# A change to a kernel

A Trainium2 kernel in raw Bass. Each change is traced through the code before it is run; then its result is given, and at the end why.

## The inputs

From the reference program:

~~~python
kernel_name = 'mk_conv_seq_d2_conv_nhwc64_0f0246'
~~~

The reference program's inputs, by name, type and shape:

~~~text
x: float32 [8, 256, 256, 64]
L0_conv_qkv_w: float32 [192, 64]
L0_conv_qkv_b: float32 [192]
L0_conv_proj_w: float32 [64, 64]
L0_conv_proj_b: float32 [64]
L0_conv_logit_scale: float32 [4, 1, 1]
L0_conv_cpb_w1: float32 [512, 2]
L0_conv_cpb_b1: float32 [512]
L0_conv_cpb_w2: float32 [4, 512]
L0_conv_norm1_g: float32 [64]
L0_conv_norm1_b: float32 [64]
L0_conv_norm2_g: float32 [64]
L0_conv_norm2_b: float32 [64]
L0_conv_fc1_w: float32 [256, 64]
L0_conv_fc1_b: float32 [256]
L0_conv_fc2_w: float32 [64, 256]
L0_conv_fc2_b: float32 [64]
L1_conv_w_real: float32 [64, 128, 128]
L1_conv_w_imag: float32 [64, 128, 128]
~~~

## The kernel

This version passes the check below. Parts that the changes do not touch are left out, as marked.

~~~python
from collections import namedtuple
from contextlib import ExitStack
import numpy as np
import concourse.bass as bass
from concourse import mybir
F32 = mybir.dt.float32
ALU = mybir.AluOpType
ACT = mybir.ActivationFunctionType
AX = mybir.AxisListType
P = 128
C = 64
HEADS, HD = 4, 16
WIN = 4
HID = 256
ROWS = 16
CPS = 8
# ... lines 17 to 22 stand in the diff
MODES = 128
T = 256
Group = namedtuple("Group", "s off")
def shape_constants():
    ax = np.arange(-(WIN - 1), WIN, dtype=np.float32)
# ... lines 28 to 49 left out
    amp = np.where(m == 0, 1.0, 2.0)[:, None] / T
    cr, ci = amp * np.cos(ang), -amp * np.sin(ang)
    dft = np.concatenate([fr, fi, -fi, fr], axis=1)
    inverse = np.concatenate([cr, ci], axis=1)
    average = np.concatenate([ma.T[:P], ma.T[P:]], axis=1)
# ... lines 55 to 61 stand in the diff
    NS = B * H // ROWS
    G = NS * GPS
    BL1, NCH = out.shape[0], C
    HALF = W // 2
    GC = HALF // GPS
    xr = x.rearrange("b h w c -> (b h) w c")
    yr = y.rearrange("b h c w -> (b h) c w")
    with ExitStack() as ctx:
        def sb(name, cols):
            return ctx.enter_context(nc.sbuf_tensor(name, [P, cols], F32))
        def sem(name):
            return ctx.enter_context(nc.semaphore(name))
        ps = ctx.enter_context(nc.psum_tensor("ps", [P, 8, 512], F32))
        arena = sb("arena", 2 * T * C)
        used = [0]
        def carve(cols):
            a = used[0]
            used[0] += cols
            assert used[0] <= 2 * T * C
            return arena[:, a:a + cols]
        ident = carve(P)
        wqkv = carve(2 * 3 * C).rearrange("p (a n) -> p a n", a=2)
        wproj = carve(C)
# ... lines 85 to 94 stand in the diff
        cb1 = carve(4)
        cw2 = carve(4 * HEADS).rearrange("p (k h) -> p k h", k=4)
        hid = carve(4 * RELS).rearrange("p (k r) -> p k r", k=4)
# ... lines 98 to 111 stand in the diff
        oT = carve(SLOTS * P).rearrange("p (s g n) -> p s g n", s=SLOTS, g=4)
        nd, nsq = [carve(SC) for _ in range(2)], [carve(SC) for _ in range(2)]
        lsum, lssq, lrt, lrs = ([carve(SLOTS) for _ in range(2)] for _ in range(4))
        x1 = [carve(SC) for _ in range(2)]
        x1o2 = [carve(SC) for _ in range(2)]
        x1T = carve(PAIRS * P)
        hT = carve(2 * 2 * 512).rearrange("p (a k n) -> p a k n", a=2, k=2)
        h2 = carve(SC)
        yo = carve(SC)
        ystripe = carve(ROWS * HALF).rearrange("p (r q n) -> p r q n", r=ROWS, q=GPS)
# ... lines 122 to 125 left out
        amat = [sb(f"amat{i}", 512) for i in range(NB)]
        xch = [sb(f"xch{i}", 512) for i in range(NB)]
        orow = arena[:, :].rearrange("p (k n c) -> p k n c", k=2, c=C)
        att = ps[:, 0:4, :]
        S = att[:, :, 0:256].rearrange("p h (s m) -> p h s m", m=32)
# ... lines 131 to 137 stand in the diff
        squared, summed = sem("squared"), sem("summed")
        rooted, factor = sem("rooted"), sem("factor")
        qk_norm, v_put, xo_put = sem("qk_norm"), sem("v_put"), sem("xo_put")
        qkT_ps, qkT_sb = sem("qkT_ps"), sem("qkT_sb")
        S_ps, biased, maxed, shifted = sem("S_ps"), sem("biased"), sem("maxed"), sem("shifted")
        exped, prob_sum, probs, probT_sb = sem("exped"), sem("prob_sum"), sem("probs"), sem("probT_sb")
        pv_ps, oT_sb, proj_ps = sem("pv_ps"), sem("oT_sb"), sem("proj_ps")
        ln1_d, ln1_sq, ln1_ss, ln1_rt, ln1_n = (sem(f"ln1_{n}") for n in ("d", "sq", "ss", "rt", "n"))
        ln2_d, ln2_sq, ln2_ss, ln2_rt, ln2_n = (sem(f"ln2_{n}") for n in ("d", "sq", "ss", "rt", "n"))
        x1_sb, x1T_ps, x1T_sb = sem("x1_sb"), sem("x1T_ps"), sem("x1T_sb")
        fc1_ps, gelued, fc2_ps = sem("fc1_ps"), sem("gelued"), sem("fc2_ps")
        y_sb, yT_ps, yT_sb, y_out = sem("y_sb"), sem("yT_ps"), sem("yT_sb"), sem("y_out")
        w_in = [sem("w_in0"), sem("w_in1")]
        v_ps, v_sb, m_ps, m_sb = sem("v_ps"), sem("v_sb"), sem("m_ps"), sem("m_sb")
        m_out = [sem(f"m_out{i}") for i in range(NB)]
        ch_in = [sem(f"ch_in{i}") for i in range(NB)]
        o_ps, o_act, o_dve, rows_out = sem("o_ps"), sem("o_act"), sem("o_dve"), sem("rows_out")
        def there(g):
            return not isinstance(g.s, int) or 0 <= g.s * GPS + g.off < G
        def need(eng, s, per, g, n):
            if there(g):
                eng.wait_ge(s, g.s * (GPS * per) + (g.off * per + n))
        def over_groups(eng, step):
            for k in range(GPS):
                step(0, k)
            if NS > 1:
# ... lines 164 to 178 stand in the diff
            n = [0]
# ... lines 180 to 186 stand in the diff
            for h in range(HEADS):
                const(wproj[32 * h:32 * h + HD, :], proj_wt[h * HD:h * HD + HD, :])
            const(wproj[HD:HD + 1, :], proj_b)
# ... lines 190 to 197 stand in the diff
            const(cw1[0:2, :], cpb_w1t)
            const(cco[0:2, :], coords)
            const(cb1, cpb_b1)
            const(cw2, cpb_w2t.rearrange("(k p) h -> p k h", k=4))
            const(dftm[:, :], dft)
# ... lines 203 to 205 left out
            def mix_loads(c2, j, first):
                if not first:
                    sp.wait_ge(v_ps, c2 * 2 + (j - 1))
                sp.dma_start(wri[j][:, 0:P], w_real[bass.ds(c2 * 2 + j, 1)].rearrange("a m k -> (a m) k")).then_inc(w_in[j], 16)
                sp.dma_start(wri[j][:, P:2 * P], w_imag[bass.ds(c2 * 2 + j, 1)].rearrange("a m k -> (a m) k")).then_inc(w_in[j], 16)
            def mix_store(c2, j):
                sp.wait_ge(m_sb, c2 * 2 + j + 1)
                sp.dma_start(mix[bass.ds(c2 * 2 + j, 1)].rearrange("a p n -> (a p) n"), amat[j][:, :]).then_inc(m_out[j], 16)
# ... lines 214 to 222 left out
            def load_x(g):
                par = g.off % 2
# ... lines 225 to 227 left out
                src = xr[bass.ds(g.s * ROWS, ROWS)] if g.off < GPS else xr[bass.ds((g.s + 1) * ROWS, ROWS)]
                for sl in range(SLOTS):
                    c0 = (sl % 2) * HALF + q * GC + (sl // 2) * CPS
                    sp.dma_start(xin[par][:, sl, :], src[:, c0:c0 + CPS, :]).then_inc(x_in[par], 16)
            def store_y(s):
                need(sp, yT_sb, 1, Group(s, GPS - 1), 1)
                for a in range(2):
                    sp.dma_start(
                        yr[bass.ds(s * ROWS, ROWS), :, a * HALF:(a + 1) * HALF].rearrange("r c n -> c r n"),
                        ystripe[a * C:(a + 1) * C].rearrange("p r q n -> p r (q n)")).then_inc(y_out, 16)
            load_x(Group(0, 0))
            load_x(Group(0, 1))
            def step(s, k):
# ... lines 241 to 247 stand in the diff
            if NS > 2:
                with sp.Fori(1, NS - 1) as s:
                    for k in range(GPS):
                        step(s, k)
# ... lines 252 to 259 stand in the diff
            def channel_in(b, cq, j, before):
                if before is not None:
                    sp.wait_ge(o_ps, before)
                c = cq * NB + j
                sp.dma_start(amat[j][:, :], mix[bass.ds(c, 1)].rearrange("a p n -> (a p) n")).then_inc(ch_in[j], 16)
# ... lines 265 to 272 left out
        @block.tensor
        def _(pe):
            mm = pe.matmul
            pe.wait_ge(consts, consts_in)
# ... lines 277 to 291 stand in the diff
                    pe.wait_ge(v_sb, c2 * 2 + (j - 1))
                mm(mmb[j], wri[j][:, 0:P], dftm[:, 0:512], start=True, stop=False)
                mm(mmb[j], wri[j][:, P:2 * P], dftm[:, 512:1024], start=False, stop=True).then_inc(v_ps, 1)
            def mix_step2(c2, j, first):
# ... lines 296 to 298 left out
                for k in range(2):
                    for r in range(2):
                        ins = mm(ps[:, j, k * T:(k + 1) * T], vri[j][:, r * T + k * P:r * T + (k + 1) * P],
                                 invm[:, r * T:(r + 1) * T], start=(r == 0), stop=(r == 1))
                ins.then_inc(m_ps, 1)
# ... lines 304 to 307 left out
            with pe.Fori(1, NCH // 2) as c2:
                for j in range(2):
                    mix_step(c2, j, False)
# ... lines 311 to 405 stand in the diff
                                     qkT[32 * h:32 * h + HD, sl, 0, 32 * g:32 * g + 32],
                                     qkT[32 * h:32 * h + HD, sl, 1, 32 * g:32 * g + 32],
# ... lines 408 to 426 stand in the diff
                if not first:
                    pe.wait_ge(o_dve if j % 2 else o_act, cq * 2 + (b * (NCH // 2) + j // 2 - 1))
                for k in range(2):
                    for r in range(2):
                        ins = mm(ps[:, j, k * T:(k + 1) * T], amat[j][:, r * T + k * P:r * T + (k + 1) * P],
                                 xch[j][:, r * T:(r + 1) * T], start=(r == 0), stop=(r == 1))
                ins.then_inc(o_ps, 1)
# ... lines 434 to 437 left out
                    for j in range(NB):
                        channel(b, cq, j, False)
        @block.scalar
# ... lines 441 to 449 stand in the diff
                if not first:
                    act.wait_ge(m_ps, c2 * 2 + (j - 1))
                f(vri[j][:, :], mmb[j], ACT.Copy).then_inc(v_sb, 1)
            for j in range(2):
                mix_step(0, j, True)
            with act.Fori(1, NCH // 2) as c2:
# ... lines 456 to 472 stand in the diff
                    f(pr, pr, ACT.Exp).then_inc(exped, 1)
# ... lines 474 to 515 stand in the diff
                f(orow[:, :, :, bass.ds(cq * NB + j, 1)].rearrange("p k n c -> p (k n) c"),
                  ps[:, j, :].unsqueeze(2), ACT.Copy).then_inc(o_act, 1)
            act.wait_ge(y_out, 32 * NS)
# ... lines 519 to 532 left out
        @block.vector
        def _(dve):
            tt, ts = dve.tensor_tensor, dve.tensor_scalar
# ... lines 536 to 542 stand in the diff
            dve.wait_ge(made, 4)
            for k in range(4):
# ... lines 545 to 558 stand in the diff
                    dve.wait_ge(m_out[j], c2 * 16)
                tt(amat[j][:, :], ps[:, j, :], avgm[:, :], ALU.add).then_inc(m_sb, 1)
            for j in range(2):
                mix_step(0, j, True)
            with dve.Fori(1, NCH // 2) as c2:
                for j in range(2):
# ... lines 565 to 608 stand in the diff
                    dve.reciprocal(rn, rt).then_inc(factor, 1)
# ... lines 610 to 639 stand in the diff
                dve.tensor_copy(orow[:, :, :, bass.ds(cq * NB + j, 1)].rearrange("p k n c -> p (k n) c"),
                                ps[:, j, :].unsqueeze(2)).then_inc(o_dve, 1)
            dve.wait_ge(y_out, 32 * NS)
# ... lines 643 to 649 left out
        def _(pool):
            tt = pool.tensor_tensor
            pool.memset(ident, 0.0).then_inc(made_id, 1)
            pool.wait_ge(made_id, 1)
            pool.affine_select(out=ident, in_=ident, compare_op=ALU.not_equal, fill=1.0, base=0,
                               pattern=[[-1, P]], channel_multiplier=1).then_inc(made_id, 1)
# ... lines 656 to 668 stand in the diff
                if there(i1):
                    need(pool, maxed, 1, i1, 1)
# ... lines 671 to 712 stand in the diff
         "fc1_wt": t("fc1_w"), "fc1_b": cols("fc1_b"), "fc2_wt": t("fc2_w"), "fc2_b": row("fc2_b"),
         "w_real": np.asarray(inputs[L1 + "w_real"]), "w_imag": np.asarray(inputs[L1 + "w_imag"])}
    a.update(shape_constants())
# ... lines 716 to 732 left out
~~~

## The check

Each version is built for the chip and then run in the instruction-level simulator with its race detector on. The run must end, and the outputs must be finite and agree with the reference within bounds. A version can fail by a data race, a semaphore race, a deadlock, NaN or inf, wrong values, a read of memory that it has not written, or a refusal by the build. The simulator fills memory that was never written with NaN and refuses most reads of bytes that still belong to an earlier tile.

## Change 1, to the kernel above

~~~diff
--- before.py
+++ after.py
@@ -17,6 +17,7 @@
 SLOTS = 8
 PAIRS = SLOTS // 2
 GPS = 4
+LAG = 4
 OFF = -30000.0
 RELS = (2 * WIN - 1) ** 2
 KERNEL = 25
@@ -55,7 +56,7 @@
     return {"coords": coords, "pick": pick.reshape(RELS + 1, 32 * P),
             "dft": dft.astype(np.float32), "inverse": inverse.astype(np.float32),
             "average": average.astype(np.float32)}
-def swin_then_fourier(nc, x, qkv_wt, qkv_b, proj_wt, proj_b, logit_scale, cpb_w1t, cpb_b1, cpb_w2t,
+def swin_then_fourier(nc, x, qkv_wt, qkv_b, v_b, proj_wt, proj_b, logit_scale, cpb_w1t, cpb_b1, cpb_w2t,
                       n1g, n1b, n2g, n2b, fc1_wt, fc1_b, fc2_wt, fc2_b, w_real, w_imag,
                       coords, pick, dft, inverse, average, out, y, mix):
     B, H, W, _ = x.shape
@@ -85,10 +86,11 @@
         w1 = carve(2 * HID).rearrange("p (a n) -> p a n", a=2)
         b1 = carve(2)
         w2 = carve(2 * C).rearrange("p (k n) -> p k n", k=2)
-        bqkv = carve(3 * C)
+        bqk = carve(2 * C)
+        bvcol, pickb, wproj2 = carve(1), carve(P), carve(C)
         g1, o1, g2, o2, b2 = (carve(C) for _ in range(5))
         scale = carve(HEADS)
-        eps = carve(1)
+        eps, warm = carve(1), carve(1)
         relb = carve(HEADS * 32).rearrange("p (h m) -> p h m", h=HEADS)
         picks = carve(32 * P).rearrange("p (m q) -> p m q", m=32)
         cw1, cco = carve(512), carve(RELS)
@@ -98,14 +100,15 @@
         table = carve(HEADS)
         SC = SLOTS * C
         xin = [carve(SC).rearrange("p (s c) -> p s c", s=SLOTS) for _ in range(2)]
-        xo1 = [carve(SC) for _ in range(2)]
+        xo1 = [carve(SC) for _ in range(4)]
         xT = [carve(PAIRS * P).rearrange("p (s n) -> p s n", s=PAIRS) for _ in range(2)]
-        qkv = carve(SLOTS * 3 * C).rearrange("p (s n) -> p s n", s=SLOTS)
+        qk = carve(SLOTS * 2 * C).rearrange("p (s n) -> p s n", s=SLOTS)
         sq = carve(SLOTS * 2 * C)
         ss, rt, rn = (carve(SLOTS * 2 * HEADS) for _ in range(3))
         qkn = carve(SLOTS * 2 * P).rearrange("p (s k h d) -> p s k h d", s=SLOTS, k=2, h=HEADS)
         qkT = carve(SLOTS * 2 * P).rearrange("p (s k n) -> p s k n", s=SLOTS, k=2)
-        vpad = [carve(SLOTS * P).rearrange("p (s h d) -> p s h d", s=SLOTS, h=HEADS) for _ in range(2)]
+        vpad = [sb(f"vpad{i}", SLOTS * P)[:, :].rearrange("p (s h d) -> p s h d", s=SLOTS, h=HEADS)
+                for i in range(4)]
         prob = carve(HEADS * SLOTS * 32).rearrange("p (h s m) -> p h s m", h=HEADS, s=SLOTS)
         mx, sm, rs = (carve(HEADS * SLOTS) for _ in range(3))
         probT = carve(HEADS * SLOTS * 32).rearrange("p (h s n) -> p h s n", h=HEADS, s=SLOTS)
@@ -131,7 +134,8 @@
         PV = att[:, :, 256:512].rearrange("p g (s n) -> p g s n", n=32)
         mmb = [ps[:, 4, :], ps[:, 5, :]]
         acc, tr = ps[:, 6, :], ps[:, 7, :]
-        consts, made, set_up, made_id = sem("consts"), sem("made"), sem("set_up"), sem("made_id")
+        consts, made, set_up = sem("consts"), sem("made"), sem("set_up")
+        made_id, pick_made = sem("made_id"), sem("pick_made")
         x_in = [sem("x_in0"), sem("x_in1")]
         xT_ps, xT_sb = sem("xT_ps"), sem("xT_sb")
         qkv_ps, qkv_sb = sem("qkv_ps"), sem("qkv_sb")
@@ -164,15 +168,16 @@
                 with eng.Fori(1, NS) as s:
                     for k in range(GPS):
                         step(s, k)
-            for k in range(2):
+            for k in range(LAG):
                 step(NS, k)
+        last = Group(NS - 1, GPS - 1)
         def row(t):
             return t.unsqueeze(1).to_broadcast([P, SLOTS, C])
         def slots(t):
             return t.rearrange("p (s c) -> p s c", s=SLOTS)
         def per_slot(t):
             return t.unsqueeze(2).to_broadcast([P, SLOTS, C])
-        consts_in = 16 * 27
+        consts_in = 16 * 30
         block = ctx.enter_context(nc.Block())
         @block.sync
         def _(sp):
@@ -180,7 +185,7 @@
             def const(dst, src):
                 n[0] += 1
                 sp.dma_start(dst, src).then_inc(consts, 16)
-            sp.wait_ge(set_up, 6)
+            sp.wait_ge(set_up, 7)
             for a in range(2):
                 const(wqkv[a * C:a * C + C, a, :], qkv_wt)
                 const(w1[a * C:a * C + C, a, :], fc1_wt)
@@ -190,8 +195,9 @@
             const(b1, fc1_b)
             const(w2, fc2_wt.rearrange("(k p) n -> p k n", k=2))
             const(scale, logit_scale.partition_broadcast(P))
-            const(bqkv[:, 0:C], qkv_b[0, 0:C].partition_broadcast(P))
-            const(bqkv[:, 2 * C:3 * C], qkv_b[0, 2 * C:3 * C].partition_broadcast(P))
+            const(bqk[:, 0:C], qkv_b[0, 0:C].partition_broadcast(P))
+            for h in range(HEADS):
+                const(bvcol[32 * h:32 * h + HD, :], v_b[h * HD:h * HD + HD, :])
             for dst, src in ((g1, n1g), (o1, n1b), (g2, n2g), (o2, n2b), (b2, fc2_b)):
                 const(dst, src[0, :].partition_broadcast(P))
             const(picks[0:RELS + 1], pick.rearrange("r (m q) -> r m q", m=32))
@@ -241,7 +247,7 @@
                 if k < 2 or not isinstance(s, int) or s < NS - 1:
                     if there(Group(s, k + 2)):
                         load_x(Group(s, k + 2))
-                if k == 1 and not (isinstance(s, int) and s == 0):
+                if k == GPS - 1 and not (isinstance(s, int) and s == 0):
                     store_y(s - 1)
             for k in range(GPS):
                 step(0, k)
@@ -252,8 +258,8 @@
             if NS > 1:
                 for k in range(GPS):
                     step(NS - 1, k)
-            step(NS, 0)
-            step(NS, 1)
+            for k in range(LAG):
+                step(NS, k)
             sp.wait_ge(y_out, 32 * NS)
             for j in range(2):
                 sp.wait_ge(m_out[j], 16 * (NCH // 2))
@@ -277,15 +283,17 @@
             for k in range(4):
                 mm(acc[:, k * RELS:(k + 1) * RELS], cw1[0:2, k * P:(k + 1) * P], cco[0:2, :],
                    start=True, stop=True).then_inc(made, 1)
-            pe.wait_ge(set_up, 7)
+            pe.wait_ge(set_up, 8)
             for k in range(4):
                 ins = mm(tr[0:RELS, 0:HEADS], hid[:, k, :], cw2[:, k, :], start=(k == 0), stop=(k == 3))
             ins.then_inc(made, 1)
-            pe.wait_ge(set_up, 9)
+            pe.wait_ge(set_up, 10)
             for m in range(32):
                 ins = mm(acc.rearrange("p (m h) -> p m h", h=HEADS)[:, m, :], picks[0:RELS + 1, m, :],
                          table[0:RELS + 1, :], start=True, stop=True)
             ins.then_inc(made, 1)
+            pe.wait_ge(made_id, 12)
+            mm(tr[:, 0:C], pickb, wproj, start=True, stop=True).then_inc(made, 1)
             def mix_step(c2, j, first):
                 pe.wait_ge(w_in[j], c2 * 32 + 32)
                 if not first:
@@ -311,95 +319,21 @@
                 for j in range(2):
                     mix_step2(c2, j, False)
             pe.wait_ge(m_sb, NCH)
-            pe.wait_ge(set_up, 10)
-            pe.wait_ge(made_id, 7)
+            pe.wait_ge(set_up, 14)
+            pe.wait_ge(made_id, 11)
             def step(s, k):
-                i0, i1, i2 = Group(s, k), Group(s, k - 1), Group(s, k - 2)
+                i0, i1, i2, i3, i4, i5 = (Group(s, k - d) for d in range(6))
                 par = k % 2
-                if there(i0):
-                    pe.wait_ge(x_in[par], s * (2 * SLOTS * 16) + (k // 2 + 1) * SLOTS * 16)
-                    need(pe, x1T_sb, 1, i1._replace(off=k - 2), 1)
-                    for p in range(PAIRS):
-                        ins = pe.transpose(tr[:, p * P:(p + 1) * P],
-                                           xin[par][:, 2 * p:2 * p + 2, :].rearrange("p s c -> p (s c)"), ident)
-                    ins.then_inc(xT_ps, 1)
-                if there(i2):
-                    need(pe, x1T_sb, 1, i2, 1)
-                    for j in range(4):
-                        if j < 2:
-                            need(pe, qkT_sb, 4, i1, 3 + j)
-                        else:
-                            need(pe, gelued, 4, i2, j - 1)
-                        mm(mmb[j % 2], w1[:, j // 2, (j % 2) * P:(j % 2 + 1) * P], x1T,
-                           start=True, stop=True).then_inc(fc1_ps, 1)
-                if there(i0):
-                    need(pe, xT_sb, 1, i0, 1)
-                    for p in range(PAIRS):
-                        if p < 2:
-                            need(pe, gelued, 4, i2, 3 + p)
-                            if not there(i2):
-                                need(pe, qkT_sb, 4, i1, 3 + p)
-                        else:
-                            need(pe, qkv_sb, 4, i0, p - 1)
-                        mm(mmb[p % 2][:, 0:6 * C], xT[par][:, p, :], wqkv.rearrange("p a n -> p (a n)"),
-                           start=True, stop=True).then_inc(qkv_ps, 1)
-                if there(i2):
-                    need(pe, gelued, 4, i2, 4)
-                    for sl in range(SLOTS):
-                        for kk in range(2):
-                            ins = mm(acc[:, sl * C:(sl + 1) * C],
-                                     hT[:, sl % 2, kk, (sl // 2) * P:(sl // 2 + 1) * P], w2[:, kk, :],
-                                     start=(kk == 0), stop=(kk == 1))
-                    ins.then_inc(fc2_ps, 1)
-                if there(i1):
-                    pe.wait_ge(made_id, 7)
-                    need(pe, probT_sb, 1, i1, 1)
-                    need(pe, v_put, 1, i1, 1)
-                    need(pe, oT_sb, 1, i2, 1)
-                    vp = vpad[(k - 1) % 2]
-                    for sl in range(SLOTS):
-                        for g in range(4):
-                            for h in range(HEADS):
-                                ins = mm(PV[32 * h:32 * h + 32, g, sl, :], vp[32 * g:32 * g + 32, sl, h, :],
-                                         probT[32 * g:32 * g + 32, h, sl, :], start=True, stop=True,
-                                         tile_position=(32 * g, 32 * h))
-                    ins.then_inc(pv_ps, 1)
-                def qk_transposed(f):
-                    if f < 2:
-                        need(pe, qk_norm, 1, i0, 1)
-                        need(pe, qkv_sb, 4, i0, 3 + f)
-                    else:
-                        need(pe, qkT_sb, 4, i0, f - 1)
-                    for j in range(4):
-                        ins = pe.transpose(mmb[f % 2][:, j * P:(j + 1) * P],
-                                           qkn[:, 2 * f + j // 2, j % 2, :, :].rearrange("p h d -> p (h d)"), ident)
-                    ins.then_inc(qkT_ps, 1)
-                if there(i0):
-                    qk_transposed(0)
-                    qk_transposed(1)
-                if there(i1):
-                    need(pe, oT_sb, 1, i1, 1)
-                    need(pe, ln2_d, 3, i2, 1)
-                    for sl in range(SLOTS):
-                        ins = mm(acc[:, sl * C:(sl + 1) * C], oT[:, sl, :, :].rearrange("p g n -> p (g n)"), wproj,
-                                 start=True, stop=True)
-                    ins.then_inc(proj_ps, 1)
-                if there(i0):
-                    qk_transposed(2)
-                    qk_transposed(3)
-                if there(i2):
-                    need(pe, y_sb, 2, i2, 2)
-                    need(pe, xT_sb, 1, i0, 1)
-                    if not there(i0):
-                        need(pe, x1T_sb, 1, i2, 1)
-                    for p in range(PAIRS):
-                        ins = pe.transpose(tr[:, p * P:(p + 1) * P], yo[:, p * P:(p + 1) * P], ident)
-                    ins.then_inc(yT_ps, 1)
+                def turn(dst, tiles, done):
+                    for j, t in enumerate(tiles):
+                        ins = pe.transpose(dst[:, j * P:(j + 1) * P], t, ident)
+                    ins.then_inc(done, 1)
                 def scores(sl):
-                    pe.wait_ge(made_id, 7)
-                    need(pe, qkT_sb, 4, i0, sl // 2 + 1)
+                    pe.wait_ge(made_id, 11)
                     if sl == 0:
-                        need(pe, biased, 1, i1, 1)
+                        need(pe, oT_sb, 1, i3, 1)
+                    if sl % 2 == 0:
+                        need(pe, qkT_sb, 4, i1, sl // 2 + 1)
                     for h in range(HEADS):
                         for g in range(4):
                             ins = mm(S[32 * g:32 * g + 32, h, sl, :],
@@ -408,19 +342,105 @@
                                      start=True, stop=True, tile_position=(32 * h, 32 * g))
                     if sl == SLOTS - 1:
                         ins.then_inc(S_ps, 1)
-                if there(i0):
-                    for sl in range(SLOTS - 2):
+                def weighted(sl):
+                    if sl == 0:
+                        pe.wait_ge(made_id, 11)
+                        need(pe, probT_sb, 1, i2, 1)
+                        need(pe, v_put, 4, i2, 4)
+                        need(pe, biased, 1, i1, 1)
+                    for g in range(4):
+                        for h in range(HEADS):
+                            ins = mm(PV[32 * h:32 * h + 32, g, sl, :], vpad[(k - 2) % 4][32 * g:32 * g + 32, sl, h, :],
+                                     probT[32 * g:32 * g + 32, h, sl, :], start=True, stop=True,
+                                     tile_position=(32 * g, 32 * h))
+                    if sl == SLOTS - 1:
+                        ins.then_inc(pv_ps, 1)
+                def qk_turned(f):
+                    if f == 0:
+                        need(pe, qk_norm, 1, i0, 1)
+                    if f < 2:
+                        need(pe, gelued, 4, i3, 3 + f)
+                        if not there(i3):
+                            need(pe, v_put, 4, i0, 3 + f)
+                    else:
+                        need(pe, qkT_sb, 4, i0, f - 1)
+                    turn(mmb[f % 2], [qkn[:, 2 * f + j // 2, j % 2, :, :].rearrange("p h d -> p (h d)")
+                                      for j in range(4)], qkT_ps)
+                for sl in range(SLOTS):
+                    if there(i1):
                         scores(sl)
-                if there(i1):
-                    need(pe, x1_sb, 3, i1, 2)
-                    need(pe, yT_sb, 1, i2, 1)
+                    if sl == 3 and there(i0):
+                        pe.wait_ge(x_in[par], s * (2 * SLOTS * 16) + (k // 2 + 1) * SLOTS * 16)
+                        need(pe, yT_sb, 1, i5, 1)
+                        if not there(i5):
+                            need(pe, x1T_sb, 1, i4, 1)
+                            need(pe, xT_sb, 1, i1, 1)
+                        turn(tr, [xin[par][:, 2 * p:2 * p + 2, :].rearrange("p s c -> p (s c)")
+                                  for p in range(PAIRS)], xT_ps)
+                if there(i4):
+                    need(pe, gelued, 4, i4, 4)
+                    need(pe, ln1_d, 2, i3, 2)
+                    if not there(i3):
+                        need(pe, ln2_d, 3, i5, 1)
+                    for sl in range(SLOTS):
+                        for kk in range(2):
+                            ins = mm(acc[:, sl * C:(sl + 1) * C],
+                                     hT[:, sl % 2, kk, (sl // 2) * P:(sl // 2 + 1) * P], w2[:, kk, :],
+                                     start=(kk == 0), stop=(kk == 1))
+                    ins.then_inc(fc2_ps, 1)
+                if there(i0):
                     need(pe, xT_sb, 1, i0, 1)
                     for p in range(PAIRS):
-                        ins = pe.transpose(tr[:, p * P:(p + 1) * P], x1[(k - 1) % 2][:, p * P:(p + 1) * P], ident)
-                    ins.then_inc(x1T_ps, 1)
-                if there(i0):
-                    for sl in range(SLOTS - 2, SLOTS):
-                        scores(sl)
+                        if p < 2:
+                            need(pe, qkT_sb, 4, i1, 3 + p)
+                        else:
+                            need(pe, v_put, 4, i0, p - 1)
+                        mm(mmb[p % 2][:, 0:6 * C], xT[par][:, p, :], wqkv.rearrange("p a n -> p (a n)"),
+                           start=True, stop=True).then_inc(qkv_ps, 1)
+                for sl in range(SLOTS):
+                    if there(i2):
+                        weighted(sl)
+                    if sl == 1 and there(i3):
+                        need(pe, x1_sb, 3, i3, 2)
+                        need(pe, xT_sb, 1, i0, 1)
+                        if not there(i0):
+                            need(pe, yT_sb, 1, i5, 1)
+                            need(pe, xT_sb, 1, last, 1)
+                        turn(tr, [x1[(k - 3) % 2][:, p * P:(p + 1) * P] for p in range(PAIRS)], x1T_ps)
+                if there(i3):
+                    need(pe, x1T_sb, 1, i3, 1)
+                    for j in range(4):
+                        if j < 2:
+                            need(pe, v_put, 4, i0, 3 + j)
+                            if not there(i0):
+                                need(pe, qkT_sb, 4, last, 3 + j)
+                                need(pe, gelued, 4, i4, 3 + j)
+                        else:
+                            need(pe, gelued, 4, i3, j - 1)
+                        mm(mmb[j % 2], w1[:, j // 2, (j % 2) * P:(j % 2 + 1) * P], x1T,
+                           start=True, stop=True).then_inc(fc1_ps, 1)
+                if there(i4):
+                    need(pe, y_sb, 2, i4, 2)
+                    need(pe, x1T_sb, 1, i3, 1)
+                    if not there(i3):
+                        need(pe, yT_sb, 1, i5, 1)
+                    turn(tr, [yo[:, p * P:(p + 1) * P] for p in range(PAIRS)], yT_ps)
+                for sl in range(SLOTS):
+                    if there(i2):
+                        if sl == 0:
+                            need(pe, oT_sb, 1, i2, 1)
+                            need(pe, ln2_d, 3, i4, 1)
+                            if not there(i4):
+                                need(pe, ln1_d, 2, i3, 2)
+                        ins = mm(acc[:, sl * C:(sl + 1) * C], oT[:, sl, :, :].rearrange("p g n -> p (g n)"),
+                                 wproj2, start=True, stop=True)
+                        if sl == SLOTS - 1:
+                            ins.then_inc(proj_ps, 1)
+                    if there(i0):
+                        if sl in (3, 4):
+                            qk_turned(sl - 3)
+                        if sl in (6, 7):
+                            qk_turned(sl - 4)
             over_groups(pe, step)
             def channel(b, cq, j, first):
                 pe.wait_ge(ch_in[j], cq * 32 + (b * (NCH // NB) + 1) * 32)
@@ -441,9 +461,9 @@
         def _(act):
             f = act.activation
             act.wait_ge(consts, consts_in)
-            act.wait_ge(set_up, 8)
+            act.wait_ge(set_up, 9)
             f(table[0:RELS, :], table[0:RELS, :], ACT.Sigmoid).then_inc(set_up, 1)
-            act.wait_ge(set_up, 11)
+            act.wait_ge(set_up, 12)
             f(scale, scale, ACT.Exp).then_inc(set_up, 1)
             def mix_step(c2, j, first):
                 act.wait_ge(v_ps, c2 * 2 + j + 1)
@@ -456,17 +476,25 @@
                 for j in range(2):
                     mix_step(c2, j, False)
             def step(s, k):
-                i0, i1, i2 = Group(s, k), Group(s, k - 1), Group(s, k - 2)
+                i0, i1, i2, i3, i4, i5 = (Group(s, k - d) for d in range(6))
                 par = k % 2
+                def norm_square(g, kk, d, sqd, ssd, last, prev):
+                    need(act, d, last, g, last)
+                    need(act, ssd, 1, prev, 1)
+                    f(nsq[kk], nd[kk], ACT.Square).then_inc(sqd, 1)
+                def norm_root(g, kk, ssd, rtd, nn, prev):
+                    need(act, ssd, 1, g, 1)
+                    need(act, nn, 2, prev, 1)
+                    f(lrt[kk], lssq[kk], ACT.Sqrt, scale=1.0 / C, bias=eps).then_inc(rtd, 1)
+                def qk_out(j):
+                    need(act, qkT_ps, 4, i0, j + 1)
+                    if j == 0:
+                        need(act, S_ps, 1, i1, 1)
+                    f(qkT[:, 2 * j:2 * j + 2, :, :].rearrange("p s k n -> p (s k n)"), mmb[j % 2],
+                      ACT.Copy).then_inc(qkT_sb, 1)
                 if there(i0):
                     need(act, xT_ps, 1, i0, 1)
                     f(xT[par].rearrange("p s n -> p (s n)"), tr, ACT.Copy).then_inc(xT_sb, 1)
-                if there(i2):
-                    for j in range(4):
-                        need(act, fc1_ps, 4, i2, j + 1)
-                        if j == 0:
-                            need(act, fc2_ps, 1, i2._replace(off=k - 3), 1)
-                        f(hT[:, j // 2, j % 2, :], mmb[j % 2], ACT.Gelu, bias=b1[:, j % 2:j % 2 + 1]).then_inc(gelued, 1)
                 if there(i1):
                     need(act, shifted, 1, i1, 1)
                     pr = prob.rearrange("p h s m -> p (h s m)")
@@ -474,42 +502,33 @@
                 if there(i0):
                     need(act, qkv_sb, 4, i0, 4)
                     need(act, summed, 2, i1, 1)
-                    f(sq.rearrange("p (s n) -> p s n", s=SLOTS), qkv[:, :, 0:2 * C], ACT.Square).then_inc(squared, 1)
+                    f(sq, qk.rearrange("p s n -> p (s n)"), ACT.Square).then_inc(squared, 1)
+                if there(i4):
+                    norm_square(i4, 1, ln2_d, ln2_sq, ln2_ss, 3, i5)
+                if there(i0):
                     need(act, summed, 2, i0, 2)
                     need(act, factor, 2, i1, 1)
                     f(rt, ss, ACT.Sqrt).then_inc(rooted, 1)
-                def norm_root(g, kk, d, sqd, ssd, rtd, nn, last, prev):
-                    need(act, d, last, g, last)
-                    need(act, ssd, 1, prev, 1)
-                    f(nsq[kk], nd[kk], ACT.Square).then_inc(sqd, 1)
-                    need(act, ssd, 1, g, 1)
-                    need(act, nn, 2, prev, 1)
-                    f(lrt[kk], lssq[kk], ACT.Sqrt, scale=1.0 / C, bias=eps).then_inc(rtd, 1)
+                if there(i4):
+                    norm_root(i4, 1, ln2_ss, ln2_rt, ln2_n, i5)
+                if there(i3):
+                    f(warm, eps, ACT.Gelu)
                 if there(i2):
-                    norm_root(i2, 1, ln2_d, ln2_sq, ln2_ss, ln2_rt, ln2_n, 3, Group(s, k - 3))
-                if there(i1):
-                    need(act, pv_ps, 1, i1, 1)
-                    need(act, proj_ps, 1, i2, 1)
+                    need(act, pv_ps, 1, i2, 1)
+                    need(act, proj_ps, 1, i3, 1)
                     f(oT.rearrange("p s g n -> p g s n"), PV, ACT.Copy).then_inc(oT_sb, 1)
-                if there(i0):
+                if there(i3):
                     for j in range(4):
-                        need(act, qkT_ps, 4, i0, j + 1)
+                        need(act, fc1_ps, 4, i3, j + 1)
                         if j == 0:
-                            need(act, S_ps, 1, i1, 1)
-                        f(qkT[:, 2 * j:2 * j + 2, :, :].rearrange("p s k n -> p (s k n)"), mmb[j % 2],
-                          ACT.Copy).then_inc(qkT_sb, 1)
-                if there(i1):
-                    norm_root(i1, 0, ln1_d, ln1_sq, ln1_ss, ln1_rt, ln1_n, 2, Group(s, k - 2))
+                            need(act, fc2_ps, 1, i4, 1)
+                        f(hT[:, j // 2, j % 2, :], mmb[j % 2], ACT.Gelu, bias=b1[:, j % 2:j % 2 + 1]).then_inc(gelued, 1)
+                if there(i0):
+                    for j in range(4):
+                        qk_out(j)
                 if there(i2):
-                    need(act, yT_ps, 1, i2, 1)
-                    q = (k - 2) % GPS
-                    if q == 0 and not (isinstance(s, int) and s == 0):
-                        act.wait_ge(y_out, s * 32)
-                    f(ystripe[:, :, q, :].rearrange("p r (i j) -> p i r j", j=CPS),
-                      tr.rearrange("p (i r j) -> p i r j", i=PAIRS, j=CPS), ACT.Copy).then_inc(yT_sb, 1)
-                if there(i1):
-                    need(act, x1T_ps, 1, i1, 1)
-                    f(x1T, tr, ACT.Copy).then_inc(x1T_sb, 1)
+                    norm_square(i2, 0, ln1_d, ln1_sq, ln1_ss, 2, i3)
+                    norm_root(i2, 0, ln1_ss, ln1_rt, ln1_n, i3)
             over_groups(act, step)
             def put(b, cq, j):
                 act.wait_ge(o_ps, cq * NB + (b * NCH + j + 1))
@@ -536,7 +555,8 @@
             dve.memset(wqkv, 0.0).then_inc(set_up, 1)
             dve.memset(wproj, 0.0).then_inc(set_up, 1)
             dve.memset(w1, 0.0).then_inc(set_up, 1)
-            dve.memset(bqkv, 0.0).then_inc(set_up, 1)
+            dve.memset(bqk, 0.0).then_inc(set_up, 1)
+            dve.memset(bvcol, 0.0).then_inc(set_up, 1)
             dve.memset(table, OFF / 16).then_inc(set_up, 1)
             dve.memset(eps, 1e-5).then_inc(set_up, 1)
             dve.wait_ge(consts, consts_in)
@@ -545,14 +565,16 @@
                 ins = ts(hid[:, k, :], acc[:, k * RELS:(k + 1) * RELS], cb1[:, k:k + 1], 0.0, ALU.add, ALU.max)
             ins.then_inc(set_up, 1)
             dve.wait_ge(made, 5)
-            dve.wait_ge(set_up, 7)
+            dve.wait_ge(set_up, 8)
             dve.tensor_copy(table[0:RELS, :], tr[0:RELS, 0:HEADS]).then_inc(set_up, 1)
             dve.wait_ge(made, 6)
             ts(relb.rearrange("p h m -> p m h"), acc[:, 0:P].rearrange("p (m h) -> p m h", h=HEADS),
                16.0, None, ALU.mult).then_inc(set_up, 1)
-            dve.wait_ge(set_up, 10)
+            dve.wait_ge(set_up, 11)
             ts(scale, scale, float(np.float32(np.log(100.0))), None, ALU.min).then_inc(set_up, 1)
-            dve.wait_ge(set_up, 12)
+            dve.wait_ge(set_up, 13)
+            dve.wait_ge(made, 7)
+            dve.tensor_copy(wproj2, tr[:, 0:C]).then_inc(set_up, 1)
             def mix_step(c2, j, first):
                 dve.wait_ge(m_ps, c2 * 2 + j + 1)
                 if not first:
@@ -565,44 +587,64 @@
                     mix_step(c2, j, False)
             pr3 = prob.rearrange("p h s m -> p (h s) m")
             def step(s, k):
-                i0, i1, i2, i3 = (Group(s, k - d) for d in range(4))
-                def qkv_bias(p):
-                    need(dve, qkv_ps, 4, i0, p + 1)
-                    if p == 0:
-                        need(dve, qk_norm, 1, i1, 1)
-                        need(dve, v_put, 1, i1, 1)
-                        need(dve, squared, 1, i1, 1)
-                    tt(qkv[:, 2 * p:2 * p + 2, :], mmb[p % 2][:, 0:6 * C].rearrange("p (s n) -> p s n", s=2),
-                       bqkv.unsqueeze(1).to_broadcast([P, 2, 3 * C]), ALU.add).then_inc(qkv_sb, 1)
+                i0, i1, i2, i3, i4, i5 = (Group(s, k - d) for d in range(6))
+                def norm_sums(src, g, kk, d, n0, last):
+                    dve.tensor_reduce(lsum[kk], slots(src), AX.X, ALU.add).then_inc(d, 1)
+                    need(dve, d, last, g, n0 + 1)
+                    dve.scalar_tensor_tensor(slots(nd[kk]), per_slot(lsum[kk]), 1.0 / C, slots(src),
+                                             ALU.mult, ALU.subtract).then_inc(d, 1)
+                def norm_scale(g, kk, sqd, ssd, rtd, nn):
+                    need(dve, sqd, 1, g, 1)
+                    dve.tensor_reduce(lssq[kk], slots(nsq[kk]), AX.X, ALU.add).then_inc(ssd, 1)
+                    need(dve, rtd, 1, g, 1)
+                    dve.reciprocal(lrs[kk], lrt[kk]).then_inc(nn, 1)
+                    need(dve, nn, 2, g, 1)
+                    tt(slots(nd[kk]), slots(nd[kk]), per_slot(lrs[kk]), ALU.mult).then_inc(nn, 1)
                 if there(i1):
                     need(dve, S_ps, 1, i1, 1)
                     need(dve, probT_sb, 1, i2, 1)
                     tt(prob, S, relb.unsqueeze(2).to_broadcast([P, HEADS, SLOTS, 32]), ALU.add).then_inc(biased, 1)
+                if there(i1):
                     need(dve, biased, 1, i1, 1)
                     need(dve, shifted, 1, i2, 1)
                     dve.tensor_reduce(mx, pr3, AX.X, ALU.max).then_inc(maxed, 1)
-                if there(i0):
-                    qkv_bias(0)
-                    qkv_bias(1)
+                if there(i4):
+                    need(dve, fc2_ps, 1, i4, 1)
+                    tt(slots(h2), slots(acc), row(b2), ALU.add).then_inc(ln2_d, 1)
+                if there(i0):
+                    for p in range(PAIRS):
+                        need(dve, qkv_ps, 4, i0, p + 1)
+                        if p == 0:
+                            need(dve, qk_norm, 1, i1, 1)
+                            need(dve, squared, 1, i1, 1)
+                            need(dve, pv_ps, 1, i4, 1)
+                        tt(qk[:, 2 * p:2 * p + 2, :],
+                           mmb[p % 2][:, 0:6 * C].rearrange("p (s n) -> p s n", s=2)[:, :, 0:2 * C],
+                           bqk.unsqueeze(1).to_broadcast([P, 2, 2 * C]), ALU.add).then_inc(qkv_sb, 1)
+                        dve.tensor_copy(vpad[k][:, 2 * p:2 * p + 2, :, 0:HD],
+                                        mmb[p % 2][:, 0:6 * C].rearrange("p (s n) -> p s n", s=2)[:, :, 2 * C:3 * C]
+                                        .rearrange("p s (h d) -> p s h d", h=HEADS)).then_inc(v_put, 1)
+                if there(i4):
+                    need(dve, ln2_d, 3, i4, 1)
+                    need(dve, y_sb, 2, i5, 2)
+                    norm_sums(h2, i4, 1, ln2_d, 1, 3)
+                if there(i0):
+                    need(dve, squared, 1, i0, 1)
+                    need(dve, rooted, 1, i1, 1)
+                    dve.tensor_reduce(ss, sq.rearrange("p (n d) -> p n d", d=HD), AX.X, ALU.add).then_inc(summed, 1)
+                    need(dve, summed, 2, i0, 1)
+                    ts(ss, ss, 1e-24, None, ALU.max).then_inc(summed, 1)
+                if there(i3):
+                    need(dve, x1T_ps, 1, i3, 1)
+                    dve.tensor_copy(x1T, tr).then_inc(x1T_sb, 1)
                 if there(i1):
                     need(dve, exped, 1, i1, 1)
                     dve.tensor_reduce(sm, pr3, AX.X, ALU.add).then_inc(prob_sum, 1)
                     need(dve, prob_sum, 2, i1, 1)
                     need(dve, probs, 1, i2, 1)
                     dve.reciprocal(rs, sm).then_inc(prob_sum, 1)
-                if there(i0):
-                    qkv_bias(2)
-                    qkv_bias(3)
-                    need(dve, squared, 1, i0, 1)
-                    need(dve, rooted, 1, i1, 1)
-                    dve.tensor_reduce(ss, sq.rearrange("p (n d) -> p n d", d=HD), AX.X, ALU.add).then_inc(summed, 1)
-                    need(dve, summed, 2, i0, 1)
-                    ts(ss, ss, 1e-24, None, ALU.max).then_inc(summed, 1)
-                if there(i1):
-                    need(dve, probs, 1, i1, 1)
-                    need(dve, pv_ps, 1, i2, 1)
-                    dve.transpose(probT.rearrange("p h s n -> p (h s n)"),
-                                  prob.rearrange("p h s m -> p (h s m)")).then_inc(probT_sb, 1)
+                if there(i4):
+                    norm_scale(i4, 1, ln2_sq, ln2_ss, ln2_rt, ln2_n)
                 if there(i0):
                     need(dve, rooted, 1, i0, 1)
                     need(dve, qk_norm, 1, i1, 1)
@@ -610,30 +652,23 @@
                     need(dve, factor, 2, i0, 1)
                     rq = rn.rearrange("p (s k h) -> p s k h", s=SLOTS, k=2)[:, :, 0, :]
                     tt(rq, rq, scale.unsqueeze(1).to_broadcast([P, SLOTS, HEADS]), ALU.mult).then_inc(factor, 1)
-                def norm_sums(src, g, kk, d, n0, last, sq_prev, prev):
-                    dve.tensor_reduce(lsum[kk], slots(src), AX.X, ALU.add).then_inc(d, 1)
-                    need(dve, d, last, g, n0 + 1)
-                    dve.scalar_tensor_tensor(slots(nd[kk]), per_slot(lsum[kk]), 1.0 / C, slots(src),
-                                             ALU.mult, ALU.subtract).then_inc(d, 1)
-                def norm_scale(g, kk, sqd, ssd, rtd, nn, prev):
-                    need(dve, sqd, 1, g, 1)
-                    dve.tensor_reduce(lssq[kk], slots(nsq[kk]), AX.X, ALU.add).then_inc(ssd, 1)
-                    need(dve, rtd, 1, g, 1)
-                    dve.reciprocal(lrs[kk], lrt[kk]).then_inc(nn, 1)
-                    need(dve, nn, 2, g, 1)
-                    tt(slots(nd[kk]), slots(nd[kk]), per_slot(lrs[kk]), ALU.mult).then_inc(nn, 1)
+                if there(i1):
+                    need(dve, probs, 1, i1, 1)
+                    need(dve, pv_ps, 1, i2, 1)
+                    dve.transpose(probT.rearrange("p h s n -> p (h s n)"),
+                                  prob.rearrange("p h s m -> p (h s m)")).then_inc(probT_sb, 1)
+                if there(i4):
+                    need(dve, yT_ps, 1, i4, 1)
+                    if k == 0 and not (isinstance(s, int) and s < 2):
+                        dve.wait_ge(y_out, s * 32 - 32)
+                    dve.tensor_copy(ystripe[:, :, k, :].rearrange("p r (i j) -> p i r j", j=CPS),
+                                    tr.rearrange("p (i r j) -> p i r j", i=PAIRS, j=CPS)).then_inc(yT_sb, 1)
                 if there(i2):
-                    need(dve, fc2_ps, 1, i2, 1)
-                    tt(slots(h2), slots(acc), row(b2), ALU.add).then_inc(ln2_d, 1)
-                    need(dve, ln2_d, 3, i2, 1)
-                    need(dve, y_sb, 2, i3, 2)
-                    norm_sums(h2, i2, 1, ln2_d, 1, 3, None, None)
-                    norm_scale(i2, 1, ln2_sq, ln2_ss, ln2_rt, ln2_n, i3)
-                if there(i1):
-                    need(dve, proj_ps, 1, i1, 1)
-                    need(dve, x1_sb, 3, i2, 2)
-                    norm_sums(acc, i1, 0, ln1_d, 0, 2, None, None)
-                    norm_scale(i1, 0, ln1_sq, ln1_ss, ln1_rt, ln1_n, i2)
+                    need(dve, proj_ps, 1, i2, 1)
+                    need(dve, x1_sb, 3, i3, 2)
+                    norm_sums(mmb[0], i2, 0, ln1_d, 0, 2)
+                if there(i2):
+                    norm_scale(i2, 0, ln1_sq, ln1_ss, ln1_rt, ln1_n)
             over_groups(dve, step)
             def put(b, cq, j):
                 dve.wait_ge(o_ps, cq * NB + (b * NCH + j + 1))
@@ -656,13 +691,16 @@
             pool.memset(qkn, 0.0).then_inc(made_id, 1)
             for v in vpad:
                 pool.memset(v, 0.0).then_inc(made_id, 1)
-            pool.wait_ge(made_id, 5)
+            pool.wait_ge(made_id, 7)
             for v in vpad:
                 pool.memset(v[:, :, :, HD:HD + 1], 1.0).then_inc(made_id, 1)
-            pool.wait_ge(made_id, 7)
+            pool.wait_ge(made_id, 11)
             pool.wait_ge(consts, consts_in)
+            pool.tensor_copy(pickb, ident).then_inc(pick_made, 1)
+            pool.wait_ge(pick_made, 1)
+            tt(pickb[:, HD:HD + 1], pickb[:, HD:HD + 1], bvcol, ALU.add).then_inc(made_id, 1)
             def step(s, k):
-                i0, i1, i2, i3 = (Group(s, k - d) for d in range(4))
+                i0, i1, i2, i3, i4, i5 = (Group(s, k - d) for d in range(6))
                 par = k % 2
                 hs = HEADS * SLOTS
                 pr3 = prob.rearrange("p h s m -> p (h s) m")
@@ -671,42 +709,38 @@
                     tt(pr3, pr3, mx.unsqueeze(2).to_broadcast([P, hs, 32]), ALU.subtract).then_inc(shifted, 1)
                 if there(i0):
                     pool.wait_ge(x_in[par], s * (2 * SLOTS * 16) + (k // 2 + 1) * SLOTS * 16)
-                    tt(slots(xo1[par]), xin[par], row(o1), ALU.add).then_inc(xo_put, 1)
+                    tt(slots(xo1[k]), xin[par], row(o1), ALU.add).then_inc(xo_put, 1)
                 if there(i1):
                     need(pool, prob_sum, 2, i1, 2)
                     tt(pr3, pr3, rs.unsqueeze(2).to_broadcast([P, hs, 32]), ALU.mult).then_inc(probs, 1)
+                if there(i4):
+                    need(pool, ln2_n, 2, i4, 2)
+                    need(pool, yT_ps, 1, Group(s, k - 5), 1)
+                    tt(slots(nd[1]), slots(nd[1]), row(g2), ALU.mult).then_inc(y_sb, 1)
+                    need(pool, y_sb, 2, i4, 1)
+                    tt(yo, x1o2[k % 2], nd[1], ALU.subtract).then_inc(y_sb, 1)
                 if there(i0):
                     need(pool, factor, 2, i0, 2)
                     need(pool, qkT_ps, 4, i1, 4)
-                    need(pool, pv_ps, 1, i2, 1)
                     tt(qkn.rearrange("p s k h d -> p (s k h) d")[:, :, 0:HD],
-                       qkv[:, :, 0:2 * C].rearrange("p s (n d) -> p s n d", d=HD),
+                       qk.rearrange("p s (n d) -> p (s n) d", d=HD),
                        rn.unsqueeze(2).to_broadcast([P, SLOTS * 2 * HEADS, HD]), ALU.mult).then_inc(qk_norm, 1)
-                    pool.tensor_copy(vpad[par][:, :, :, 0:HD],
-                                     qkv[:, :, 2 * C:3 * C].rearrange("p s (h d) -> p s h d", d=HD)).then_inc(v_put, 1)
                 if there(i2):
-                    kk = (k - 2) % 2
-                    need(pool, ln2_n, 2, i2, 2)
-                    need(pool, yT_ps, 1, i3, 1)
-                    tt(slots(nd[1]), slots(nd[1]), row(g2), ALU.mult).then_inc(y_sb, 1)
-                    need(pool, y_sb, 2, i2, 1)
-                    tt(yo, x1o2[kk], nd[1], ALU.subtract).then_inc(y_sb, 1)
-                if there(i1):
-                    kk = (k - 1) % 2
-                    need(pool, ln1_n, 2, i1, 2)
-                    need(pool, x1T_ps, 1, i3, 1)
+                    need(pool, ln1_n, 2, i2, 2)
+                    need(pool, x1T_ps, 1, i4, 1)
                     tt(slots(nd[0]), slots(nd[0]), row(g1), ALU.mult).then_inc(x1_sb, 1)
-                    need(pool, x1_sb, 3, i1, 1)
-                    tt(x1[kk], xo1[kk], nd[0], ALU.subtract).then_inc(x1_sb, 1)
-                    need(pool, x1_sb, 3, i1, 2)
-                    tt(slots(x1o2[kk]), slots(x1[kk]), row(o2), ALU.add).then_inc(x1_sb, 1)
+                    need(pool, x1_sb, 3, i2, 1)
+                    tt(x1[k % 2], xo1[(k - 2) % 4], nd[0], ALU.subtract).then_inc(x1_sb, 1)
+                    need(pool, x1_sb, 3, i2, 2)
+                    tt(slots(x1o2[k % 2]), slots(x1[k % 2]), row(o2), ALU.add).then_inc(x1_sb, 1)
             over_groups(pool, step)
 def arrays_of(inputs):
     L0, L1 = "L0_conv_", "L1_conv_"
     t = lambda n: np.ascontiguousarray(np.asarray(inputs[L0 + n]).T)
     row = lambda n: np.asarray(inputs[L0 + n]).reshape(1, -1)
     cols = lambda n: np.ascontiguousarray(np.asarray(inputs[L0 + n]).reshape(-1, P).T)
-    a = {"x": np.asarray(inputs["x"]), "qkv_wt": t("qkv_w"), "qkv_b": row("qkv_b"), "proj_wt": t("proj_w"),
+    a = {"x": np.asarray(inputs["x"]), "qkv_wt": t("qkv_w"), "qkv_b": row("qkv_b"),
+         "v_b": np.asarray(inputs[L0 + "qkv_b"])[2 * C:].reshape(-1, 1), "proj_wt": t("proj_w"),
          "proj_b": row("proj_b"), "logit_scale": np.asarray(inputs[L0 + "logit_scale"]).reshape(-1),
          "cpb_w1t": t("cpb_w1"), "cpb_b1": cols("cpb_b1"), "cpb_w2t": t("cpb_w2"),
          "n1g": row("norm1_g"), "n1b": row("norm1_b"), "n2g": row("norm2_g"), "n2b": row("norm2_b"),
~~~

### Trace

1. Diff by hunk.
- `LAG = 4`, new argument `v_b`.
- Carves: `bqk`, `bvcol`, `pickb`, `wproj2`, `warm`; `xo1` grows to 4, `qkv` becomes `qk`, and `vpad` becomes four separate SBUF tensors.
- Semaphore `pick_made`; `over_groups` tail of LAG steps; `last`; `consts_in` 16*30; set-up counts shifted.
- Tensor: set-up matmul `pickb`×`wproj` into `tr`; the step rewritten with lags i1 to i5 over the banks `att`, `mmb[0]` (4), `mmb[1]` (5), `acc` (6), `tr` (7).
- Scalar: Gelu warm-up, `norm_square`/`norm_root` split, `x1T` and `ystripe` copies moved out.
- Vector: takes `vpad`, `x1T` and `ystripe` copies; LN1 sums now read `mmb[0]`.
- Pool: `pickb`, new indices for `xo1`, `x1`, `x1o2`.
- Host: `v_b`.

2. Do the set-up counts close? Vector memsets wqkv, wproj, w1, bqk, bvcol, table, eps: set_up 7, and `sp.wait_ge(set_up, 7)` matches. hid makes 8 (PE waits 8). The table copy makes 9 (Scalar waits 9), Sigmoid makes 10 (PE waits 10), relb 11, min 12, Exp 13, and the `wproj2` copy 14 (PE waits 14). made: 4, 5, 6, then 7 from the `pickb` matmul. made_id: ident 1, select 2, qkn 3, four memsets 7, four ones 11, pickb 12; PE waits 12. All agree.

3. Constants: the two old bias loads become one plus four, a net of three, so 27 becomes 30. `pickb` column HD gets `bvcol` added to the identity, so `pickb.T @ wproj` adds the v bias into row HD of each product, and the four heads' contributions sum there. Row HD of head 0 is the one with `vpad` ones, and `wproj[HD]` holds the bias. This is sound. `tr` is rewritten only after `set_up` 10, which follows the table copy that reads it.

4. Space: the arena loses the two 1024-word `vpad`s and 512 words of `qkv`, and gains 1024 of `xo1` plus about 130 small words, so it shrinks. The four outside tensors add 16 KiB. The total depends on unseen lines, so no sum is formed.

5. S against PV in banks 0 to 3. `scores(0)` waits `oT_sb` of i3, the last Scalar read of PV. `weighted(0)` waits `biased` of i1, so Vector has finished with S before PE writes PV. The next `scores` comes after that. Closed by `need(pe, biased, 1, i1, 1)`.

6. `tr` (bank 7), middle step: x goes in after `yT_sb` of i5; x1 after `xT_sb` of i0; y after `x1T_sb` of i3. Each reader signals before the next writer. At the start, `yT_sb` i5 is absent, and the `xT_sb` i1 wait stands in. At the tail, the `yT_sb` wait of i5 stands in.

7. Deadlock? Vector in a middle step waits S_ps, fc2_ps i4, qkv_ps i0, squared, x1T_ps i3, exped, rooted, probs, yT_ps, proj_ps. PE issues scores, x turn, fc2, qkv, weighted with x1 turn, fc1, y turn, proj with qk turns. fc1 needs gelued, which Scalar gives after oT; oT needs pv_ps, which comes earlier in PE. qk turns need qk_norm from Pool, which follows y_sb; y_sb needs ln2_n, given by Vector before its yT_ps wait. No cycle shows.

8. `acc` (bank 6). PE writes fc2 there, then proj: `mm(acc[:, sl * C:(sl + 1) * C], oT[...], wproj2, ...)`, with proj_ps on the last slot. Before the next fc2 it waits `need(pe, ln1_d, 2, i3, 2)`, which treats LN1's two Vector instructions as readers of `acc`. Who reads the projection? Vector: `need(dve, proj_ps, 1, i2, 1)` then `norm_sums(mmb[0], i2, 0, ln1_d, 0, 2)`. `norm_sums` reduces `slots(src)` and then subtracts `slots(src)`; with src `mmb[0]`, both read bank 4. No instruction in the printed step reads the projection from `acc`: the only Vector read of `acc` is `tt(slots(h2), slots(acc), row(b2), ...)`, the fc2 result.

9. What does bank 4 hold then? First occurrence: s=0, k=2, i2 = group 0. PE's final loop puts `qk_turned(0)` at sl 3 and `qk_turned(2)` at sl 6 into `mmb[0]`, before proj_ps at sl 7. So Vector sees transposed q and k of group 2, slots 4 and 5, not group 0's projection. LN1 and then x1 are wrong for every group with an i0; finite but wrong.

10. Is that read at least ordered with PE's next write of bank 4? At k=3, i4 = Group(0, -1) is absent, so the fc2 block with its `ln1_d` wait is skipped. PE then runs qkv p=0 into `mmb[0][:, 0:6 * C]`, after `xT_sb` of group 3 and `qkT_sb` of group 2, count 3. `qkT_sb` comes from Scalar's `qk_out`, which precedes Scalar's LN1 work at k=2 and waits on no ln1_d. `xT_sb` of group 3 follows Scalar's LN1 block of k=2 in Scalar's program order, since `f(xT[par]..., tr, ACT.Copy)` heads the next step. That block has `need(act, d, last, g, last)` with d = ln1_d and last = 2, group 0. Scalar therefore cannot issue that xT copy until both Vector reads of bank 4 have finished, and PE waits on that copy.

11. Step 10's suspicion therefore closes for the qkv write at k=3, by Scalar's queue order. For later steps `need(pe, ln1_d, 2, i3, 2)` closes it directly.

12. Other accessors of bank 4 in the same window: Scalar's `qk_out(2)` copies `mmb[0]` after qkT_ps 3 of group 2. Vector's reads wait only on proj_ps of group 0. PE signals qkT_ps 3 at sl 6 and proj_ps at sl 7, a few matmuls apart. Nothing orders Scalar's read of bank 4 against Vector's two reads; neither waits on the other before `norm_square`. Both span all 128 partitions. The Trainium skill's page on PSUM says that two engines on one bank and quadrant at once collide, a ScalarE read with a VectorE read included, so this is an unordered bank conflict.

13. The tail: at s=NS, k=0, i0 is absent, and bank 4 last held qkv, qk or fc1 data. fc1 j=2 of i3 writes `mmb[0]`, and Scalar's Gelu reads it after fc1_ps 3. proj follows fc1 in PE's order, and Vector's LN1 read can meet Gelu, though oT and other waits leave that timing open. Scalar's copy for j=2 in the main steps is the clearer meeting.

14. Remaining points. `x1[k % 2]` is written for i2 and read one step later as `x1[(k - 3) % 2]`, same parity. `xo1[(k - 2) % 4]` matches `xo1[k]` of two steps earlier. `vpad[k]` rewritten at i0 waits `pv_ps` of i4. These hold.

15. Weighing. The projection goes to `acc` while LN1 reads `mmb[0]`: the values are wrong on every schedule. The same read is unordered with Scalar's `qk_out` read of bank 4, a PSUM bank conflict that the race detector would meet at k=2, long before outputs are compared. If the detector passes over read against read, wrong values remain. The forecast is a data race, with wrong values second.

Verdict before the run: it fails with a data race (chance of passing: 3 in 100).

### Result

The version failed with a data race.

~~~text
PsumBankConflict: PSUM bank conflict (core 0): DVE READ(ps) and the earlier Activation READ(ps) both use PSUM bank 4, partitions 0-31, and nothing orders them: the earlier instruction is Activation instruction #89 and engine DVE is only synchronized with Activation instructions through #87.
Prior Instruction I-4802 : ACT Activation wait:S[qkT_ps]>=11 out=[dt.float32@arena_set+16278:[[32768, 128], [1, 512]]] in=[dt.float32@ps_set+2048:[[4096, 128], [1, 512]], 0, 1, 0] func=ActivationFunctionType.Copy  update:S[qkT_sb]++1
Current Instruction I-5629 : DVE TensorReduce wait:S[proj_ps]>=1 out=[dt.float32@arena_set+22518:[[32768, 128], [1, 8]]] in=[dt.float32@ps_set+2048:[[4096, 128], [64, 8], [1, 64]]] op=AluOpType.add axis=AxisListType.X  update:S[ln1_d]++1
Prior Instruction Traceback:
  File 
~~~

## Trying a fix

Steps 8 and 12 found this. Offset 2048 is bank 4, `mmb[0]`; Activation #89, with `qkT_ps` at 11, is `qk_out(2)` of group 2. The DVE TensorReduce behind `proj_ps` 1 is LN1 of group 0, whose projection lies in `acc`. Its source must be `acc`.

~~~diff
--- before.py
+++ after.py
@@ -667,5 +667,5 @@
                     need(dve, proj_ps, 1, i2, 1)
                     need(dve, x1_sb, 3, i3, 2)
-                    norm_sums(mmb[0], i2, 0, ln1_d, 0, 2)
+                    norm_sums(acc, i2, 0, ln1_d, 0, 2)
                 if there(i2):
                     norm_scale(i2, 0, ln1_sq, ln1_ss, ln1_rt, ln1_n)
~~~

LN1 now reads bank 6 after `proj_ps`, and the next writer of `acc` waits for `ln1_d` 2 of that group, through the fc2 block or, where i4 is absent, the proj block. Scalar never reads bank 6, so the conflict closes and LN1 gets its projection. No count or space total changes. What remains is a fault that the early stop hid, perhaps in the tail steps or in left-out lines; none shows in the printed waits. Chance of passing: 89 in 100.

The patched version stopped with an error in the simulator.

~~~text
ValueError: sem-ge-reg wait on semaphore #140 (ln2_n) compares with register Activation_tmp_4887 = -1, which the hardware reads as unsigned 4294967295. A wait value must be between 0 and 2147483647.
~~~

### A second try, on top of the first

The run shows the bank 4 conflict gone and a second fault that it hid. The message names `ln2_n` and a register of -1. `norm_root` does `need(act, nn, 2, prev, 1)`, and the change passes `i5` as `prev`. For a loop variable `there` is always true, so `need` computes 8s + (2(k - 5) + 1), which at s=1, k=0 is 8 - 9 = -1: that group is number -1. The change set this off by moving LN2 to lag 4. A repair has to keep the wait's order and a value of at least 0. The count 2 gives 0 there, and later waits for the whole scale step of `prev`. Vector issues it before the `ln2_ss` that Scalar has already awaited, so it adds no cycle. The other printed i5 waits in the loop ask for the full count and reach 0, so they stand.

~~~diff
--- before.py
+++ after.py
@@ -485,5 +485,5 @@
                 def norm_root(g, kk, ssd, rtd, nn, prev):
                     need(act, ssd, 1, g, 1)
-                    need(act, nn, 2, prev, 1)
+                    need(act, nn, 2, prev, 2)
                     f(lrt[kk], lssq[kk], ACT.Sqrt, scale=1.0 / C, bias=eps).then_inc(rtd, 1)
                 def qk_out(j):
~~~

At s=1, k=0 the LN2 wait becomes 8 - 8 = 0, and every later value is larger. Vector reaches both `ln2_n` increments of the previous group without anything from Scalar's current step, so no deadlock follows; LN1 uses the same helper and stays sound. The waits on `ln2_ss`, `y_sb`, `yT_sb` and `yT_ps` for i5 also start at 0. The remaining risk is a hidden fault in the loop or tail, or a negative count in a left-out line. Chance of passing: 86 in 100.

The patched version passed the check.

The run confirms that the two edits together pass; the first alone stopped with the error above, the second was not run alone, and the patched version was not run on a chip. They cure both faults. The larger `ln2_n` and `ln1_n` counts ask for no new order: the last `ln2_d` or `ln1_d` increment that Scalar awaits first comes after Vector's wait for Pool's `y_sb` or `x1_sb` of `prev`, and Pool signals that only after both increments. Nothing of the change is given up.

## Why change 1 failed

The Trainium skill's PSUM page decides the first fault: two engines on one bank and quadrant at once collide, reads against reads included. Before the change LN1 read `acc`, the bank that the projection writes and that Scalar's step does not touch. A chip would be harmed: the page records an error and wrong data for overlapping reads, and the operand is wrong on any schedule. Not run on a chip.

The second fault has its own rule, from the message: a wait value must lie between 0 and 2147483647. Before the change LN2's `prev` lagged by three groups, which kept its value positive.

The trace in hindsight. The forecast was right about the first fault. Steps 8 and 9 found the wrong operand, and step 12 named the pair, bank and groups included.

Step 12 has one false detail: "a few matmuls apart". The last transpose of `qk_turned(2)` brings `qkT_ps` to 11, and the next PE instruction is the slot 7 projection that gives `proj_ps`, so the distance is one. Step 3 also has a false detail: `v[:, :, :, HD:HD + 1]` sets the ones for all four heads, not only head 0. Its conclusion holds, since rows 32*h + HD of `wproj` stay zero for the other heads.

The result settles the doubt in step 15 about read against read: the detector reports it. The wrong values were not reached in that run; they follow from the code.

The trace missed the negative wait. Step 6 considers an absent i5 only at the start, and no step evaluates `need` for i5 at the loop's first iteration, where `there` lets a group of number -1 through. The first try's forecast missed it too, and its run exposed it.

Step 4 left the space total open over left-out lines; the patched version passed the build. Step 13 left the tail's timing on bank 4 open. The patched version removes that read, so no run decides it.

To carry over. When a kernel's PSUM tiles are reassigned among steps, match the bank each reader names with the bank its producer writes under that semaphore, then check every other engine's access to that bank in the same quadrants, reads included, for an ordering wait. When a lag grows past the groups of one loop iteration, evaluate each wait value at the loop's first iteration too.
